# Cross-attention block with a shared expert and top-2 routed experts

A Trainium2 kernel in raw Bass, and a series of changes to it. Each change is traced through the code, then its result is given.

Sixteen token tiles go through an attention part in four groups of four, a shared expert in eight halves, and top-2 routing over sixteen experts; the fp32 operands of many products are split into a high and a low part, and `three` adds three matmuls per such product. Each engine runs its own program and is ordered with the others by counting semaphores, some of which start at 2 so that the first uses of a double buffer pass. Rows are scattered by expert into `xs_dram`, and 47 routed tiles (ROUTED) pass through transposes, an up and a down product, with results stored from the two halves of `yrow` into `ys_dram`. Expert weights come in through two halves of `raw`, and the Pool engine splits them into a ring of four slots, refilling a slot once `ry_full` shows that its expert's tiles are done. At the end the Pool engine gathers two rows per token into `yg`, and the vector engine adds them, weighted, to `x1`.

## The inputs

The reference program's inputs, by name, type and shape:

~~~text
x: float32 [16, 128, 512]
ctx_2048: float32 [16, 128, 512]
L0_xattn_Wh: float32 [4, 128, 128]
L0_xattn_wg_w: float32 [512, 512]
L0_xattn_wo_w: float32 [512, 512]
L0_xattn_gn_gamma: float32 [512]
L0_xattn_gn_beta: float32 [512]
L0_ffn_router_w: float32 [16, 512]
L0_ffn_router_bias: float32 [16]
L0_ffn_Wu: float32 [16, 512, 256]
L0_ffn_Wg: float32 [16, 512, 256]
L0_ffn_Wd: float32 [16, 256, 512]
L0_ffn_Su: float32 [1, 512, 512]
L0_ffn_Sg: float32 [1, 512, 512]
L0_ffn_Sd: float32 [1, 512, 512]
~~~

## The kernel

This version passes the check below. Parts that the changes do not touch are left out, as marked.

~~~python
import numpy as np
from contextlib import ExitStack
import concourse.bass as bass
from concourse import mybir
F32 = mybir.dt.float32
F32R = mybir.dt.float32r
BF16 = mybir.dt.bfloat16
I32 = mybir.dt.int32
U32 = mybir.dt.uint32
ALU = mybir.AluOpType
ACT = mybir.ActivationFunctionType
AX = mybir.AxisListType
P = 128
D = 512
C = D // P
NT = 16
GT = 4
NG = NT // GT
GW = GT * P
E = 16
FE = 256
FC = FE // P
TOPK = 2
ROUTED = (NT * P * TOPK + E * (P - 1)) // P
NSLOT = 4
PIECE = 1024
LN_EPS = 1e-5
GN_EPS = 1e-3
def decay_over_root(heads, s, hd):
    gam = (1.0 - 2.0 ** (-5.0 - np.arange(heads, dtype=np.float32))).astype(np.float32)
    expo = np.arange(s, dtype=np.float32)[None, :] - np.arange(s, dtype=np.float32)[:, None]
    d = np.where(expo[None] <= 0, gam[:, None, None] ** expo[None], np.float32(0.0)).astype(np.float32)
    d = d / np.sqrt(d.sum(axis=-1))[:, None, :]
    return np.ascontiguousarray(d.transpose(2, 0, 1) / np.float32(np.sqrt(hd))).astype(np.float32)
def xattn_moe(nc, x, ctx, wh, wg, wo, gamma, beta, rw, rb, Wu, Wg, Wd, Su, Sg, Sd,
              ident_c, decay_c, before_c, ramp_c, out):
    K = 1024
    xn_dram = nc.dram_tensor("xn_rows", [NT, P, D], F32, kind="Internal").ap()
    xs_dram = nc.dram_tensor("sorted_rows", [(ROUTED + 1) * P, D], F32, kind="Internal").ap()
    ys_dram = nc.dram_tensor("expert_rows", [ROUTED * P, D], F32, kind="Internal").ap()
    room = -(-nc.sbuf_base // 32) * 32
    def sb(name, at, shape, dt=F32):
        return nc.alloc_sbuf_tensor_at(name, [shape[0], int(np.prod(shape[1:]))], dt, offset=room + at)[:, :]
    def view(ap, *dims):
        names = "abcd"[:len(dims)]
        return ap.rearrange(f"p ({' '.join(names)}) -> p {' '.join(names)}", **dict(zip(names, dims)))
    def tensor(name, at, dims, dt=F32, parts=P):
        return view(sb(name, at, [parts, *dims], dt), *dims) if len(dims) > 1 else sb(name, at, [parts, *dims], dt)
# ... lines 49 to 80 left out
    HW = GW // 2
# ... lines 82 to 115 left out
    def small(name, dims, dt=F32, parts=P):
        size = 2 if dt == BF16 else 4
        t = tensor(name, top[0], dims, dt, parts)
        top[0] += -(-int(np.prod(dims)) * size // 32) * 32
        return t
# ... lines 121 to 141 left out
    with es:
        PS = es.enter_context(nc.psum_tensor("PS", [P, 8, D], F32))
        def sem(name):
            return es.enter_context(nc.semaphore(name))
# ... lines 146 to 190 left out
        def three(ps, w_hi, w_lo, m_hi, m_lo, start, stop):
            nc.tensor.matmul(ps, w_hi, m_hi, start=start, stop=False)
            nc.tensor.matmul(ps, w_hi, m_lo, start=False, stop=False)
            return nc.tensor.matmul(ps, w_lo, m_hi, start=False, stop=stop)
        @block.sync
        def _(sp):
            x_v = x.rearrange("b p d -> p b d")
            sp.dma_start(ident[:], ident_c).then_inc(early_in, 16)
            sp.dma_start(xin[:, 0, :], x[0]).then_inc(x_in[0], 16)
            sp.dma_start(wh_sb[:], wh.rearrange("h d e -> d h e")).then_inc(early_in, 16)
            for b in range(1, GT):
                sp.dma_start(xin[:, b, :], x[b]).then_inc(x_in[b], 16)
# ... lines 203 to 215 left out
            def zero_fill(g):
                for k in range(3):
                    sp.dma_start(xs_zero[bass.ds(3 * g + k, 1)].squeeze(0) if not isinstance(g, int) else xs_zero[3 * g + k],
                                 zeros[:].unsqueeze(1).broadcast_to([P, zt, D])).then_inc(zero_done, 16)
# ... lines 220 to 235 left out
            def expert_pieces(e, k0):
                at = (lambda w: w[e]) if isinstance(e, int) else (lambda w: w[bass.ds(e, 1)].squeeze(0))
                srcs = (at(Wu).rearrange("(c p) f -> p c f", p=P), at(Wg).rearrange("(c p) f -> p c f", p=P),
                        at(Wd).rearrange("(c p) f -> p c f", p=P))
                for k, src in enumerate(srcs):
                    slot = (k0 + k) % 2
                    if isinstance(e, int) and 3 * e + k < 2:
                        sp.wait_ge(pieces, 10)
                    else:
                        sp.wait_ge(expert_taken, 3 * e + (k - 1))
                    dst = raw[:, slot, :].rearrange("p (c f) -> p c f", c=src.shape[1])
                    sp.dma_start(dst, src).then_inc(expert_in[slot], 16)
# ... lines 248 to 266 left out
        def _(pool):
            done = [0]
            def split(src, hi, lo):
                nc.gpsimd.tensor_scalar(hi, src, 1.0, 0.0, ALU.mult, ALU.add).then_inc(pool_chain, 1)
                done[0] += 1
                pool.wait_ge(pool_chain, done[0])
                return nc.gpsimd.tensor_tensor(lo, src, hi.bitcast(F32), ALU.subtract)
            static = []
# ... lines 275 to 279 left out
            def load_static(k):
                pool.dma_start(raw[:, k % 2, :].rearrange("p (c f) -> p c f", c=2), static[k][0]).then_inc(piece_in[k % 2], 16)
            load_static(0)
            load_static(1)
            for k, (_, hi, lo, free) in enumerate(static):
                if k == 6:
                    pool.wait_ge(at_ready, 1)
                    pool.wait_ge(vw_full, 2 * GT * NG)
                pool.wait_ge(piece_in[k % 2], 16 * (k // 2 + 1))
                split(raw[:, k % 2, :].rearrange("p (c f) -> p c f", c=2), hi, lo).then_inc(pieces, 1)
                if k + 2 < len(static):
                    pool.wait_ge(pieces, k + 1)
                    load_static(k + 2)
            n_static = len(static)
            pool.wait_ge(pieces, n_static)
            def expert_piece(slot, k, par, nth):
                pool.wait_ge(expert_in[par], 16 * nth)
                return split(raw[:, par, :], ring_hi[:, slot, k, :], ring_hi[:, slot, 3 + k, :]).then_inc(expert_taken, 1)
            pool.wait_ge(z_full, GT * NG)
            for e in range(2):
                for k in range(3):
                    n = 3 * e + k
                    expert_piece(e % NSLOT, k, n % 2, n // 2 + 1)
            pool.wait_ge(pos_ready, 1)
            pool.wait_ge(zero_done, 16 * 3 * NG)
            for j in range(NT):
                pool.wait_ge(stage_in[j % GT], 16 * (j // GT + 1))
                for k in range(TOPK):
                    nc.gpsimd.indirect_dma_start(xs_dram, bass.IndirectOffsetOnAxis(ap=pos[:, k, j:j + 1], axis=0),
                                                 stage[:, j % GT, :], None).then_inc(scattered[j % GT], 16)
            pool.wait_ge(sz_full, NT)
            for e in range(2, NSLOT):
                for k in range(3):
                    n = 3 * e + k
                    expert_piece(e % NSLOT, k, n % 2, n // 2 + 1)
            base = done[0]
            per = 3 * NSLOT
            with pool.Fori(1, E // NSLOT) as r:
                for s in range(NSLOT):
                    last = pool.value_load(ends_i[0:1, bass.ds(NSLOT * r + (s - NSLOT), 1)], min_val=0, max_val=ROUTED)
                    pool.wait_ge(ry_full, last)
                    for k in range(3):
                        n = 3 * s + k
                        pool.wait_ge(expert_in[n % 2], 16 * (per // 2) * r + 16 * (n // 2 + 1))
                        pool.sem_inc(pool_passed, 1)
                        src = raw[:, n % 2, :]
                        hi, lo = ring_hi[:, s, k, :], ring_hi[:, s, 3 + k, :]
                        nc.gpsimd.tensor_scalar(hi, src, 1.0, 0.0, ALU.mult, ALU.add).then_inc(pool_chain, 1)
                        pool.wait_ge(pool_chain, per * r + (n + 1 + base - per))
                        nc.gpsimd.tensor_tensor(lo, src, hi.bitcast(F32), ALU.subtract).then_inc(expert_taken, 1)
            pool.wait_ge(ry_full, ROUTED)
            pool.wait_ge(expert_taken, 3 * E)
            for par in range(2):
                pool.wait_ge(y_stored[par], 16 * ((ROUTED + 1 - par) // 2))
            for j in range(NT):
                if j >= GT:
                    pool.wait_ge(yg_taken, TOPK * (j - GT + 1))
                for k in range(TOPK):
                    nc.gpsimd.indirect_dma_start(yg[:, j % GT, k, :], None, ys_dram,
                                                 bass.IndirectOffsetOnAxis(ap=pos[:, k, j:j + 1], axis=0)).then_inc(yg_in[j % GT], 16)
        @block.scalar
        def _(act):
            for s in (ctxT_ready, vw_done, py_done):
                act.sem_inc(s, 2)
            act.wait_ge(whT_full, 1)
            nc.scalar.copy(whT[:], PS[:, 0, :].rearrange("p (h d) -> p h d", h=C)).then_inc(whT_ready, 1)
# ... lines 346 to 348 left out
            nc.scalar.copy(rwT[:], PS[:, 4, 0:C * E].rearrange("p (c e) -> p c e", c=C)).then_inc(rwT_ready, 1)
            with act.Fori(0, NG) as g:
                act.wait_ge(var1, g + 1)
                nc.scalar.activation(std[:], var_eps[:], ACT.Sqrt).then_inc(std1, 1)
# ... lines 353 to 366 left out
            def x2_copy(g, o):
                for b in range(GT):
                    act.wait_ge(py_full, o + b + 1)
                    dst = x2T[:, g, :, b * P:(b + 1) * P] if isinstance(g, int) else x2T[:, bass.ds(g, 1), :, b * P:(b + 1) * P].squeeze(1)
                    nc.scalar.copy(dst, PS[:, 4 + b % 2, :].rearrange("p (c t) -> p c t", c=C)).then_inc(py_done, 1)
            def lgT_copy(o):
                act.wait_ge(py_full, o + 1)
                nc.scalar.copy(lgT[:], PS[0:E, 4, :]).then_inc(py_done, 1)
            def lg_copy(g, o):
                act.wait_ge(py_full, o + 1)
                dst = logits[:, GT * g:GT * g + GT, :] if isinstance(g, int) else logits[:, bass.ds(GT * g, GT), :]
                nc.scalar.copy(dst, PS[:, 5, 0:GT * E].rearrange("p (b e) -> p b e", b=GT)).then_inc(py_done, 1)
            def attend(g, first):
                o = 0 if first else 10 * g - 6
                act.wait_ge(var2, g + 1)
                nc.scalar.activation(std[:], var_eps[:], ACT.Sqrt).then_inc(std2, 1)
                act.wait_ge(nmr_ready, g + 1)
                for b in range(GT):
                    nc.scalar.activation(yn[:, b, :].rearrange("p (h d) -> p h d", h=C), PS[:, 0:4, b * P:(b + 1) * P],
                                         ACT.Identity, bias=nmr[:, b:b + 1], scale=rstd[:, b:b + 1]).then_inc(yn_ready, 1)
                if not first:
                    x2_copy(g - 1, o)
                    o = o + 4
                else:
                    act.wait_ge(late_in, 16 * 7)
                for c in range(C):
                    act.wait_ge(py_full, o + c + 1)
                    nc.scalar.activation(ya[:, c, :], PS[:, 4 + c % 2, :], ACT.Identity,
                                         bias=bet_c[:, c:c + 1], scale=gam_c[:, c:c + 1]).then_inc(py_done, 1)
                for c in range(C):
                    act.wait_ge(m_ready, C * g + (c + 1))
                    src = gate[:, g, c, :] if first else gate[:, bass.ds(g, 1), c, :].squeeze(1)
                    nc.scalar.copy(mT_hi[:, c, :], src).then_inc(mhi_ready, 1)
                if not first:
                    lgT_copy(o + 4)
                    lg_copy(g - 1, o + 5)
                act.wait_ge(var3, g + 1)
                nc.scalar.activation(std[:], var_eps[:], ACT.Sqrt).then_inc(std3, 1)
            act.wait_ge(zero_done, 16 * 3 * NG)
            attend(0, True)
            with act.Fori(1, NG) as g:
                attend(g, False)
            o = 10 * NG - 6
            x2_copy(NG - 1, o)
            lgT_copy(o + 4)
            lg_copy(NG - 1, o + 5)
            def shared_half(k, g, h):
                src = x2T[:, bass.ds(g, 1), :, h * HW:(h + 1) * HW].squeeze(1)
                act.wait_ge(sh_full, C * k)
                nc.scalar.copy(sx_hi[:], src).then_inc(sxhi_ready, 1)
                def hi(f):
                    act.wait_ge(sprod_ready, C * k + (f + 3))
                    nc.scalar.copy(shT_hi[:, f, :], s_prod[:, f % 2, :]).then_inc(shhi_ready, 1)
                for f in range(C):
                    act.wait_ge(sh_full, C * k + (f + 1))
                    nc.scalar.activation(s_silu[:, f % 2, :], PS[:, f % 2, 0:HW], ACT.Silu).then_inc(ssilu_ready, 1)
                    if f:
                        hi(f - 1)
                hi(C - 1)
            act.wait_ge(max_sub, 1)
            nc.scalar.activation(expl[:], tmp[:], ACT.Exp).then_inc(exp_ready, 1)
            act.wait_ge(m_split, C * NG)
            act.wait_ge(z_full, GT * NG)
            act.wait_ge(py_done, 2 + 10 * NG)
            with act.Fori(0, NG) as g:
                for h in range(2):
                    shared_half(2 * g + h, g, h)
            def load_xs(t, b):
                act.dma_start(xs[:, b, :], xs_dram[bass.ds(t * P, P), :] if not isinstance(t, int) else xs_dram[t * P:(t + 1) * P, :]
                              ).then_inc(xs_in[b], 16)
            def x_hi(n, par):
                act.wait_ge(rx_full, n + 1)
                nc.scalar.copy(xsT_hi[:, par], PS[:, par, :].rearrange("p (c t) -> p c t", c=C)).then_inc(rxhi_ready, 1)
            def silu(n, par):
                act.wait_ge(ug_full, n + 1)
                nc.scalar.activation(r_silu[:, par, :], PS[:, 2 + par, 0:FE], ACT.Silu).then_inc(rsilu_ready, 1)
            def h_hi(n, par):
                act.wait_ge(rh_full, n + 1)
                nc.scalar.copy(rhT_hi[:, par], PS[:, 4, 0:FE].rearrange("p (c t) -> p c t", c=FC)).then_inc(rhhi_ready, 1)
            def y_out(n, par, stored):
                if not isinstance(stored, int) or stored > 0:
                    act.wait_ge(y_stored[par], stored)
                act.wait_ge(ry_full, n + 1)
                nc.scalar.copy(yrow[:, par, :], PS[:, 6 + par, :]).then_inc(ry_ready, 1)
                act.wait_ge(ry_ready, n + 1)
                dst = ys_dram[n * P:(n + 1) * P, :] if isinstance(n, int) else ys_dram[bass.ds(n * P, P), :]
                act.dma_start(dst, yrow[:, par, :]).then_inc(y_stored[par], 16)
            for b in range(GT):
                act.wait_ge(scattered[b], 32 * NG)
            act.wait_ge(sz_full, NT)
            for t in range(4):
                load_xs(t, t)
            x_hi(0, 0)
            x_hi(1, 1)
            silu(0, 0)
            def step(i, k, stored):
                par = k % 2
                if stored is not None:
                    y_out(i - 1, 1 - par, stored)
                x_hi(i + 2, par)
                if not isinstance(i, int) or i + 4 <= ROUTED:
                    load_xs(i + 4, k)
                h_hi(i, par)
                silu(i + 1, 1 - par)
            for i in range(4):
                step(i, i, None if i == 0 else 16 * ((i - 1) // 2))
            last = (ROUTED - 3) // 4
            with act.Fori(1, last) as q:
                for k in range(4):
                    step(4 * q + k, k, 32 * q + 16 * ((k - 1) // 2))
            for i in range(4 * last, ROUTED - 1):
                step(i, i % 4, 16 * ((i - 1) // 2))
            i = ROUTED - 1
            y_out(i - 1, (i - 1) % 2, 16 * ((i - 1) // 2))
            h_hi(i, i % 2)
            y_out(i, i % 2, 16 * (i // 2))
        @block.vector
        def _(dve):
            ticks = [0]
            def pass_on():
                dve.sem_inc(dve_passed, 1)
            def link(ins, plain=False):
                ticks[0] = ticks[0] + 1
                ins.then_inc(dve_chain, 1)
                dve.wait_ge(dve_chain, ticks[0])
                if plain:
                    pass_on()
            for s in (x_split, z_taken, sprod_ready, sh_split, rx_split):
                dve.sem_inc(s, 2)
            nc.vector.memset(zeros[:], 0.0).then_inc(zero_ready, 1)
            nc.vector.memset(ones[:], 1.0)
            link(nc.vector.memset(scores[:], 0.0))
            dve.wait_ge(gram_hi_ready, 1)
            nc.vector.tensor_tensor(gram_lo[:], PS[:, 1, :].rearrange("p (h d) -> p h d", h=C),
                                    gram_hi[:].bitcast(F32), ALU.subtract).then_inc(gram_ready, 1)
            def normal(srcs, eps, var_sem, std_sem, n, n_std):
                for b, src in enumerate(srcs):
                    i = nc.vector.bn_stats(stats[:, b, :], src)
                link(i, plain=True)
                for b in range(GT):
                    i = nc.vector.bn_aggr(mv[:, b, :], stats[:, b, :])
                link(i)
                nc.vector.tensor_scalar(var_eps[:], mv[:, :, 1], eps, None, ALU.add).then_inc(var_sem, 1)
                dve.wait_ge(std_sem, n_std)
                return nc.vector.reciprocal(rstd[:], std[:])
            base = ticks[0]
            per = 4
            with dve.Fori(0, NG) as g:
# ... lines 515 to 521 left out
                for b in range(GT):
                    dve.wait_ge(hi_ready, GT * g + (b + 1))
                    nc.vector.tensor_tensor(xhT_lo[:, :, b * P:(b + 1) * P], PS[:, b % 2, :].rearrange("p (c t) -> p c t", c=C),
                                            xhT_hi[:, :, b * P:(b + 1) * P].bitcast(F32), ALU.subtract).then_inc(x_split, 1)
                for h in range(C):
                    dve.wait_ge(q_full, C * g + (h + 1))
                    nc.vector.tensor_copy(qT[:, h, :], PS[:, 4, :]).then_inc(q_ready, 1)
                dve.wait_ge(s_full, g + 1)
                ins = nc.vector.tensor_tensor(scores[:], PS[:, 7, :].rearrange("p (h s) -> p h s", h=C), scores[:], ALU.add)
                ins.then_inc(s_taken, 1)
                dve.wait_ge(s_taken, g + 1)
                link(nc.vector.tensor_copy(rowv[:, 0:1], scores[:, 0, 0:1]))
            ticks[0] = base + per * NG
            dve.wait_ge(late_in, 16 * 7)
            link(nc.vector.tensor_tensor(scores[:], scores[:], decay[:], ALU.mult))
            link(nc.vector.scalar_tensor_tensor(scores[:], scores[:], -1.0, scores[:], ALU.mult, ALU.max))
            nc.vector.tensor_scalar(scores[:], scores[:], 1.0, None, ALU.max).then_inc(at_ready, 1)
            def attend(g, first):
                dve.wait_ge(o_full, g + 1)
                link(normal([PS[:, 0:4, b * P:(b + 1) * P] for b in range(GT)], GN_EPS, var2, std2, g, g + 1))
                nc.vector.scalar_tensor_tensor(nmr[:], mv[:, :, 0], -1.0, rstd[:], ALU.mult, ALU.mult).then_inc(nmr_ready, 1)
                gt = [gate[:, g, c, :] if first else gate[:, bass.ds(g, 1), c, :].squeeze(1) for c in range(C)]
                o = 2 + (0 if first else 10 * g - 2)
                for c in range(C):
                    dve.wait_ge(py_done, o + (c + 1))
                    nc.vector.tensor_tensor(gt[c], ya[:, c, :], gt[c], ALU.mult).then_inc(m_ready, 1)
                for c in range(C):
                    dve.wait_ge(mhi_ready, C * g + (c + 1))
                    nc.vector.tensor_tensor(mT_lo[:, c, :], gt[c], mT_hi[:, c, :].bitcast(F32), ALU.subtract).then_inc(m_split, 1)
                if first:
                    for k in range(NG):
                        dve.wait_ge(again_in[k], 16)
                rows = [x1[:, b, :] if first else x1[:, bass.ds(GT * g + b, 1), :].squeeze(1) for b in range(GT)]
                for b in range(GT):
                    dve.wait_ge(z_full, GT * g + (b + 1))
                    nc.vector.tensor_tensor(rows[b], PS[:, 6 + b % 2, :], rows[b], ALU.add).then_inc(z_taken, 1)
                dve.wait_ge(z_taken, GT * g + (GT + 2))
                pass_on()
                link(normal(rows, LN_EPS, var3, std3, g, g + 1))
                for b in range(GT):
                    if not first:
                        dve.wait_ge(xn_stored[b], 16 * g)
                        dve.wait_ge(py_full, 10 * g - 6 + (b + 1))
                    nc.vector.tensor_scalar(xn[:, b, :], rows[b], mv[:, b, 0:1], rstd[:, b:b + 1],
                                            ALU.subtract, ALU.mult).then_inc(xn_ready, 1)
# ... lines 567 to 574 left out
            def bc_t(v):
                return v.unsqueeze(1).broadcast_to([P, NT, E])
            def bc_e(v):
                return v.unsqueeze(2).broadcast_to([P, NT, E])
# ... lines 579 to 616 left out
            nc.vector.tensor_copy(ends_i[:], ends[0:1, :])
            link(nc.vector.tensor_tensor(tcmp[:], ends[0:1, :].unsqueeze(1).broadcast_to([1, ROUTED, E]),
                                         ramp[0:1, 0:ROUTED].unsqueeze(2).broadcast_to([1, ROUTED, E]), ALU.is_le))
            link(nc.vector.tensor_reduce(tab_f[:], tcmp[:], AX.X, ALU.add))
            link(nc.vector.tensor_scalar(tab_f[:], tab_f[:], float(E - 1), None, ALU.min))
            link(nc.vector.tensor_copy(tab_e[:], tab_f[:]))
            nc.vector.tensor_scalar(tab_s[:], tab_e[:], NSLOT - 1, None, ALU.bitwise_and).then_inc(tab_ready, 1)
            def shared_half(k, g, h):
                src = x2T[:, bass.ds(g, 1), :, h * HW:(h + 1) * HW].squeeze(1)
                dve.wait_ge(sxhi_ready, k + 1)
                nc.vector.tensor_tensor(sx_lo[:], src, sx_hi[:].bitcast(F32), ALU.subtract).then_inc(sx_split, 1)
                def lo(f):
                    dve.wait_ge(shhi_ready, C * k + (f + 1))
                    nc.vector.tensor_tensor(shT_lo[:, f, :], s_prod[:, f % 2, :], shT_hi[:, f, :].bitcast(F32),
                                            ALU.subtract).then_inc(sh_split, 1)
                for f in range(C):
                    dve.wait_ge(ssilu_ready, C * k + (f + 1))
                    dve.wait_ge(sh_split, C * k + (f + 1))
                    nc.vector.tensor_tensor(s_prod[:, f % 2, :], PS[:, f % 2, HW:2 * HW], s_silu[:, f % 2, :], ALU.mult).then_inc(sprod_ready, 1)
                    if f:
                        lo(f - 1)
                lo(C - 1)
                for b in range(2):
                    dve.wait_ge(sz_full, 2 * k + (b + 1))
                    row = x1[:, bass.ds(GT * g + (2 * h + b), 1), :].squeeze(1)
                    nc.vector.tensor_tensor(row, PS[:, 2 + b, :], row, ALU.add).then_inc(sz_taken, 1)
            with dve.Fori(0, NG) as g:
                for h in range(2):
                    shared_half(2 * g + h, g, h)
            def x_lo(n, par):
                dve.wait_ge(rxhi_ready, n + 1)
                nc.vector.tensor_tensor(xsT_lo[:, par], PS[:, par, :].rearrange("p (c t) -> p c t", c=C),
                                        xsT_hi[:, par].bitcast(F32), ALU.subtract).then_inc(rx_split, 1)
            def prod(n, par):
                dve.wait_ge(rsilu_ready, n + 1)
                nc.vector.tensor_tensor(r_prod[:, par, :], PS[:, 2 + par, FE:2 * FE], r_silu[:, par, :], ALU.mult).then_inc(rprod_ready, 1)
            def h_lo(n, par):
                dve.wait_ge(rhhi_ready, n + 1)
                nc.vector.tensor_tensor(rhT_lo[:, par], PS[:, 4, 0:FE].rearrange("p (c t) -> p c t", c=FC),
                                        rhT_hi[:, par].bitcast(F32), ALU.subtract).then_inc(rh_split, 1)
            x_lo(0, 0)
            x_lo(1, 1)
            prod(0, 0)
            with dve.Fori(0, (ROUTED - 1) // 2) as q:
                for par in range(2):
                    i = 2 * q + par
                    x_lo(i + 2, par)
                    h_lo(i, par)
                    prod(i + 1, 1 - par)
            h_lo(ROUTED - 1, (ROUTED - 1) % 2)
            dve.wait_ge(sz_taken, NT)
            with dve.Fori(0, NG) as g:
                for b in range(GT):
                    dve.wait_ge(yg_in[b], 32 * g + 32)
                    row = x1[:, bass.ds(GT * g + b, 1), :].squeeze(1)
                    for k in range(TOPK):
                        ins = nc.vector.scalar_tensor_tensor(row, yg[:, b, k, :], wts[:, k, bass.ds(GT * g + b, 1)], row, ALU.mult, ALU.add)
                        if k == 0:
                            ins.then_inc(yg_taken, 1)
                            dve.wait_ge(yg_taken, 2 * GT * g + (2 * b + 1))
                    ins.then_inc(yg_taken, 1)
                    dve.wait_ge(yg_taken, 2 * GT * g + (2 * b + 2))
                    dve.sem_inc(out_ready, 1)
        @block.tensor
        def _(pe):
            def transposes(bank, srcs, width=P):
                for c, s in enumerate(srcs):
                    ins = nc.tensor.transpose(PS[:, bank, c * width:(c + 1) * width], s, ident[0:s.shape[0], 0:s.shape[0]])
                return ins
            pe.wait_ge(early_in, 32)
            transposes(0, [wh_sb[:, h, :] for h in range(C)]).then_inc(whT_full, 1)
            pe.wait_ge(whT_ready, 1)
            for h in range(C):
                ins = nc.tensor.matmul(PS[:, 1, h * P:(h + 1) * P], whT[:, h, :], whT[:, h, :], start=True, stop=True)
            ins.then_inc(gram_full, 1)
            pe.wait_ge(late_in, 16 * 7)
# ... lines 693 to 695 left out
            with pe.Fori(0, NG) as g:
                for b in range(GT):
                    pe.wait_ge(xh_ready, GT * g + (b + 1))
                    pe.wait_ge(x_split, GT * g + (b + 1))
                    transposes(b % 2, [xin[:, b, c * P:(c + 1) * P] for c in range(C)]).then_inc(px_full, 1)
                for b in range(GT):
                    pe.wait_ge(c_in[b], 16 * g + 16)
                    pe.wait_ge(ctxT_ready, GT * g + (b + 1))
                    transposes(2 + b % 2, [cin[:, b, c * P:(c + 1) * P] for c in range(C)]).then_inc(pc_full, 1)
                pe.wait_ge(x_split, GT * g + (2 + GT))
                pe.wait_ge(ctxT_ready, GT * g + (2 + GT))
                def q_mm(h):
                    pe.wait_ge(q_ready, C * g + h)
                    three(PS[:, 4, :], gram_hi[:, h, :], gram_lo[:, h, :], xhT_hi[:, h, :], xhT_lo[:, h, :],
                          True, True).then_inc(q_full, 1)
                def s_mm(h):
                    pe.wait_ge(q_ready, C * g + (h + 1))
                    if h == 0:
                        pe.wait_ge(s_taken, g)
                    for b in range(GT):
                        ins = nc.tensor.matmul(PS[:, 7, h * P:(h + 1) * P], ctxT[:, b, h, :], qT[:, h, b * P:(b + 1) * P],
                                               start=(b == 0), stop=(b == GT - 1))
                    if h == C - 1:
                        ins.then_inc(s_full, 1)
                def v_mm(b):
                    pe.wait_ge(vw_done, 2 * GT * g + (b + 1))
                    for h in range(C):
                        ins = nc.tensor.matmul(PS[:, 5 + b % 2, h * P:(h + 1) * P], ctxT[:, b, h, :], wh_sb[:, h, :],
                                               start=True, stop=True)
                    ins.then_inc(vw_full, 1)
                q_mm(0)
# ... lines 727 to 739 left out
            def x2_transposes(g, o):
                for b in range(GT):
                    pe.wait_ge(xn_ready, GT * g + (b + 1))
                    pe.wait_ge(py_done, o + (b + 1))
                    transposes(4 + b % 2, [xn[:, b, c * P:(c + 1) * P] for c in range(C)]).then_inc(py_full, 1)
            def logits_mm(g, o):
                pe.wait_ge(py_done, o + 1)
                for c in range(C):
                    src = x2T[:, g, c, :] if isinstance(g, int) else x2T[:, bass.ds(g, 1), c, :].squeeze(1)
                    ins = nc.tensor.matmul(PS[0:E, 4, :], rwT[:, c, :], src, start=(c == 0), stop=(c == C - 1))
                ins.then_inc(py_full, 1)
            def logits_turn(o):
                pe.wait_ge(py_done, o + 2)
                pe.sem_inc(pe_passed, 1)
                transposes(5, [lgT[:, b * P:(b + 1) * P] for b in range(GT)], E).then_inc(py_full, 1)
            def attend(g, first):
                o = 0 if first else 10 * g - 6
                pe.wait_ge(yn_ready, GT * g)
                for h in range(C):
                    v = vals[:, h, GT * g:GT * g + GT, :] if first else vals[:, h, bass.ds(GT * g, GT), :]
                    ins = nc.tensor.matmul(PS[:, h, :].rearrange("p (b d) -> p b d", b=GT), scores[:, h, :], v, start=True, stop=True)
                ins.then_inc(o_full, 1)
                if not first:
                    x2_transposes(g - 1, o)
                    o = o + 4
                pe.wait_ge(yn_ready, GT * g + GT)
                for c in range(C):
                    pe.wait_ge(py_done, o + (c + 1))
                    transposes(4 + c % 2, [yn[:, b, c * P:(c + 1) * P] for b in range(GT)]).then_inc(py_full, 1)
                if not first:
                    pe.wait_ge(py_done, o + 2)
                    logits_mm(g - 1, o + 4)
                pe.wait_ge(m_split, C * g + C)
                for b in range(GT):
                    pe.wait_ge(z_taken, GT * g + (b + 1))
                    for c in range(C):
                        ins = three(PS[:, 6 + b % 2, :], mT_hi[:, c, b * P:(b + 1) * P], mT_lo[:, c, b * P:(b + 1) * P],
                                    wo_hi[:, c, :], wo_lo[:, c, :], c == 0, c == C - 1)
                    ins.then_inc(z_full, 1)
                if not first:
                    logits_turn(o + 5)
# ... lines 781 to 791 left out
            def ranks():
                pe.wait_ge(both_ready, 1)
                R = PS[:, 4, 0:NT * E].rearrange("p (t e) -> p t e", t=NT)
                nc.tensor.matmul(R, before[:], both[:], start=True, stop=False)
                for t in range(NT - 1):
                    nc.tensor.matmul(R[:, t + 1:NT, :], ones[:], both[:, t:t + 1, :].broadcast_to([P, NT - 1 - t, E]),
                                     start=False, stop=(t == NT - 2))
                for t in range(NT):
                    ins = nc.tensor.matmul(PS[:, 4, NT * E:NT * E + E], ones[:], both[:, t, :], start=(t == 0), stop=(t == NT - 1))
                ins.then_inc(rank_full, 1)
            pe.wait_ge(yn_ready, GT * NG)
            pe.wait_ge(pieces, 10)
            ranks()
            with pe.Fori(0, NG) as g:
                for h in range(2):
                    k = 2 * g + h
                    pe.wait_ge(sx_split, k + 1)
                    for f in range(C):
                        pe.wait_ge(sprod_ready, C * k + (f + 1))
                        for part, (w_hi, w_lo) in enumerate(((su_hi, su_lo), (sg_hi, sg_lo))):
                            for c in range(C):
                                ins = three(PS[:, f % 2, part * HW:(part + 1) * HW], w_hi[:, c, f * P:(f + 1) * P],
                                            w_lo[:, c, f * P:(f + 1) * P], sx_hi[:, c, :], sx_lo[:, c, :], c == 0, c == C - 1)
                        ins.then_inc(sh_full, 1)
                    pe.wait_ge(sz_taken, 2 * k)
                    for f in range(C):
                        pe.wait_ge(sh_split, C * k + (f + 3))
                        for b in range(2):
                            ins = three(PS[:, 2 + b, :], shT_hi[:, f, b * P:(b + 1) * P], shT_lo[:, f, b * P:(b + 1) * P],
                                        sd_hi[:, f, :], sd_lo[:, f, :], f == 0, f == C - 1)
                            if f == C - 1:
                                ins.then_inc(sz_full, 1)
            def x_turn(n, par, b, loads):
                pe.wait_ge(xs_in[b], loads)
                pe.wait_ge(rx_split, n + 1)
                transposes(par, [xs[:, b, c * P:(c + 1) * P] for c in range(C)]).then_inc(rx_full, 1)
            def up(n, par, e, slot):
                pe.wait_ge(expert_taken, 3 * e + 2)
                pe.wait_ge(rx_split, n + 3)
                W = ring_hi[:, bass.ds(slot, 1), :, :].squeeze(1)
                ps = PS[:, 2 + par, :].rearrange("p (a f) -> p a f", a=2)
                for c in range(C):
                    hi = W[:, 0:2, c * FE:(c + 1) * FE]
                    lo = W[:, 3:5, c * FE:(c + 1) * FE]
                    ins = three(ps, xsT_hi[:, par, c, :], xsT_lo[:, par, c, :], hi, lo, c == 0, c == C - 1)
                ins.then_inc(ug_full, 1)
            def h_turn(n, par):
                pe.wait_ge(rprod_ready, n + 1)
                pe.wait_ge(rh_split, n)
                transposes(4, [r_prod[:, par, c * P:(c + 1) * P] for c in range(FC)]).then_inc(rh_full, 1)
            def down(n, par, e, slot):
                pe.wait_ge(expert_taken, 3 * e + 3)
                pe.wait_ge(rh_split, n + 1)
                if par is not None:
                    pass
                W = ring_hi[:, bass.ds(slot, 1), :, :].squeeze(1)
                for f in range(FC):
                    ins = three(PS[:, 6 + par, :], rhT_hi[:, par, f, :], rhT_lo[:, par, f, :],
                                W[:, 2, f * D:(f + 1) * D], W[:, 5, f * D:(f + 1) * D], f == 0, f == FC - 1)
                ins.then_inc(ry_full, 1)
            def tile_weights(n):
                at = (lambda t: t[0:1, n:n + 1]) if isinstance(n, int) else (lambda t: t[0:1, bass.ds(n, 1)])
                return (pe.value_load(at(tab_e), min_val=0, max_val=E - 1),
                        pe.value_load(at(tab_s), min_val=0, max_val=NSLOT - 1))
            def step(i, par, b, loads):
                x_turn(i + 2, par, b, loads)
                h_turn(i, par)
                e, slot = tile_weights(i + 1)
                up(i + 1, 1 - par, e, slot)
                e, slot = tile_weights(i)
                if not isinstance(i, int) or i >= 2:
                    pe.wait_ge(ry_ready, i - 1)
                down(i, par, e, slot)
            pe.wait_ge(tab_ready, 1)
            pe.wait_ge(sz_taken, NT)
            x_turn(0, 0, 0, 16)
            x_turn(1, 1, 1, 16)
            up(0, 0, *tile_weights(0))
            step(0, 0, 2, 16)
            step(1, 1, 3, 16)
            n_full = (ROUTED - 1 - 2) // 4
            with pe.Fori(0, n_full) as q:
                for k in range(4):
                    step(4 * q + (2 + k), k % 2, k, 16 * q + 32)
            for i in range(2 + 4 * n_full, ROUTED - 1):
                step(i, i % 2, (i + 2) % 4, 16 * ((i + 2) // 4 + 1))
            i = ROUTED - 1
            h_turn(i, i % 2)
            pe.wait_ge(ry_ready, i - 1)
            down(i, i % 2, *tile_weights(i))
_INS = {"x": "x", "ctx_2048": "ctx", "L0_xattn_Wh": "wh", "L0_xattn_wg_w": "wg", "L0_xattn_wo_w": "wo",
# ... lines 883 to 885 left out
def shape_constants():
    import ml_dtypes
    return {
        "ident_c": np.eye(P, dtype=np.float32),
        "decay_c": decay_over_root(C, P, P),
        "before_c": np.triu(np.ones((P, P), np.float32), 1).astype(ml_dtypes.bfloat16),
        "ramp_c": np.tile(np.arange(ROUTED + 1, dtype=np.float32), (P, 1)),
    }
def kernel(**inputs):
# ... lines 895 to 902 left out
    for name, a in arrays.items():
        args[name[3:]] = nc.dram_tensor(name, a.shape, mybir.dt.from_np(a.dtype), kind="ExternalInput").ap()
    out = nc.dram_tensor("out_rows", (NT, P, D), F32, kind="ExternalOutput").ap()
# ... lines 906 to 909 left out
~~~

## The check

Each version is built for the chip and then run in the instruction-level simulator with its race detector on. The run must end, and the outputs must be finite and agree with the reference within bounds. A version can fail by a data race (a PSUM bank conflict among them), a semaphore race, a deadlock, NaN or inf, wrong values, a read of memory that it has not written, or a refusal by the build. The simulator fills memory that was never written with NaN and refuses most reads of bytes that still belong to an earlier tile.

## Change 1, to the kernel above

~~~diff
--- before.py
+++ after.py
@@ -317,7 +317,7 @@
             with pool.Fori(1, E // NSLOT) as r:
                 for s in range(NSLOT):
                     last = pool.value_load(ends_i[0:1, bass.ds(NSLOT * r + (s - NSLOT), 1)], min_val=0, max_val=ROUTED)
-                    pool.wait_ge(ry_full, last)
+                    pool.wait_ge(ry_full, last + 1)
                     for k in range(3):
                         n = 3 * s + k
                         pool.wait_ge(expert_in[n % 2], 16 * (per // 2) * r + 16 * (n // 2 + 1))
~~~

The change makes the Pool loop wait for one more count of ry_full, `last + 1`, before it refills a slot of the weight ring. Two things are to be checked: whether ry_full can reach `last + 1` for every value of ends_i that the loop loads, and whether the tensor engine can finish that further tile with only the experts already in ring_hi.

`down` adds one to `ry_full` per tile and is called for tiles 0 to 46, which gives ROUTED = 47. The loop runs r = 1..3 and s = 0..3, so it loads `ends_i` at e0 = 0..11. `tcmp` and `tab_f` make `tab_e[n]` the number of ends that are at most n, capped at 15, so `last` is the tile count of experts 0 to e0. By the sizing in ROUTED, twelve experts fill at most (4096 + 12 * 127) // 128 = 43 tiles. The wait asks for 44 or less, which the count reaches.

At this wait experts up to e0 + 3 are split, and `expert_taken` is 3 * (e0 + 4). Count `last + 1` needs `down(last)`, and `step` puts `up` of tile last + 1 ahead of it. Their waits, `3 * e + 3` and `3 * e + 2`, are met for every e up to e0 + 3. So the three resident experts must own two tiles between them. Two of them with one token each suffice, and 4096 assignments over 16 experts average 256 apiece; this margin comes from the routing, not from the waits. The tensor engine goes on, and the slot is refilled after its last reader.

Verdict: it passes the check.

Result: the version passed the check.

## Change 2, to the kernel above

~~~diff
--- before.py
+++ after.py
@@ -631,7 +631,8 @@
                                             ALU.subtract).then_inc(sh_split, 1)
                 for f in range(C):
                     dve.wait_ge(ssilu_ready, C * k + (f + 1))
-                    dve.wait_ge(sh_split, C * k + (f + 1))
+                    if f >= 2:
+                        dve.wait_ge(sh_split, C * k + (f - 1))
                     nc.vector.tensor_tensor(s_prod[:, f % 2, :], PS[:, f % 2, HW:2 * HW], s_silu[:, f % 2, :], ALU.mult).then_inc(sprod_ready, 1)
                     if f:
                         lo(f - 1)
@@ -750,7 +751,7 @@
                 ins.then_inc(py_full, 1)
             def logits_turn(o):
                 pe.wait_ge(py_done, o + 2)
-                pe.sem_inc(pe_passed, 1)
+                pe.wait_ge(early_in, 32)
                 transposes(5, [lgT[:, b * P:(b + 1) * P] for b in range(GT)], E).then_inc(py_full, 1)
             def attend(g, first):
                 o = 0 if first else 10 * g - 6
@@ -815,7 +816,7 @@
                         ins.then_inc(sh_full, 1)
                     pe.wait_ge(sz_taken, 2 * k)
                     for f in range(C):
-                        pe.wait_ge(sh_split, C * k + (f + 3))
+                        pe.wait_ge(sh_split, C * k + (f + 1))
                         for b in range(2):
                             ins = three(PS[:, 2 + b, :], shT_hi[:, f, b * P:(b + 1) * P], shT_lo[:, f, b * P:(b + 1) * P],
                                         sd_hi[:, f, :], sd_lo[:, f, :], f == 0, f == C - 1)
~~~

The change rewrites the sh_split waits ahead of the s_prod writes and the shared down matmuls, and replaces an increment of pe_passed by a wait on early_in. Two things are to be checked: whether shT_lo[:, f, :] is written when the sh_split wait before its matmuls passes, and whether both readers of s_prod[:, f % 2, :] are done before the vector engine rewrites it.

`dve.sem_inc(s, 2)` starts `sh_split` at 2, and each `lo(f)` adds one. Before the down matmuls of f the tensor engine waits for `C * k + (f + 1)`, which asks for 4k + f - 1 splits, while `shT_lo[:, f, :]` is split 4k + f + 1. In half 0 the wait at f = 0 passes on the starting value. That read is unordered, but it stands behind the 24 matmuls of up group f = 3.

On the vector engine f = 1 ends with `lo(0)`, which reads `s_prod[:, 0, :]`, and the product of f = 2 rewrites it next. The scalar engine's `hi(0)` is done, because `lo(0)` waited on `shhi_ready`. For `lo(0)` itself `sh_split` would have to be 3; the new wait at k = 0, f = 2 asks for 1. `ssilu_ready` follows from up group 2, which of the products needs only that of f = 0. The Trainium skill (VectorE: DVE Perf Modes) calls the drain a start-to-start gap and no fence. The product needs one Silu after group 2, so it should precede the `shT_lo` read: a data race on `s_prod`.

Verdict: it fails with a data race.

Result: the version failed with a data race.

~~~text
RaceCondition: Single-core race (core 0)
WRITE(s_prod_85) without proper synchronization with prior op READ(s_prod_85) which is DVE instruction #323, but this WRITE is only synchronized with DVE instructions through #321.
Prior Instruction I-1988 : DVE TensorTensor wait:S[shhi_ready]>=R[DVE_tmp_1979] out=[dt.float32r@shT_lo_83_set:[[1024, 128], [1, 256]]] in=[dt.float32@s_prod_85_set:[[512, 128], [1, 256]], dt.float32@shT_hi_82_set:[[1024, 128], [1, 256]]] op=AluOpType.subtract  update:S[sh_split]++1
Current Instruction I-1993 : DVE TensorTensor wait:S[sh_split]>=R[DVE_tmp_1979] out=[dt.float32@s_prod_85_set:[[512, 128], [1, 256]]] in=[dt.float32@PS_set+256:[[4096, 128], [1, 256]], dt.float32@s_silu_84_set:[[512, 128], [1, 256]]] op=AluOpType.mult  update:S[sprod_ready]++1
~~~

## Change 3, to the kernel above

~~~diff
--- before.py
+++ after.py
@@ -333,7 +333,7 @@
                 pool.wait_ge(y_stored[par], 16 * ((ROUTED + 1 - par) // 2))
             for j in range(NT):
                 if j >= GT:
-                    pool.wait_ge(yg_taken, TOPK * (j - GT + 1))
+                    pool.wait_ge(yg_taken, j - GT + 1)
                 for k in range(TOPK):
                     nc.gpsimd.indirect_dma_start(yg[:, j % GT, k, :], None, ys_dram,
                                                  bass.IndirectOffsetOnAxis(ap=pos[:, k, j:j + 1], axis=0)).then_inc(yg_in[j % GT], 16)
@@ -443,9 +443,7 @@
             def h_hi(n, par):
                 act.wait_ge(rh_full, n + 1)
                 nc.scalar.copy(rhT_hi[:, par], PS[:, 4, 0:FE].rearrange("p (c t) -> p c t", c=FC)).then_inc(rhhi_ready, 1)
-            def y_out(n, par, stored):
-                if not isinstance(stored, int) or stored > 0:
-                    act.wait_ge(y_stored[par], stored)
+            def y_out(n, par):
                 act.wait_ge(ry_full, n + 1)
                 nc.scalar.copy(yrow[:, par, :], PS[:, 6 + par, :]).then_inc(ry_ready, 1)
                 act.wait_ge(ry_ready, n + 1)
@@ -459,27 +457,32 @@
             x_hi(0, 0)
             x_hi(1, 1)
             silu(0, 0)
-            def step(i, k, stored):
-                par = k % 2
-                if stored is not None:
-                    y_out(i - 1, 1 - par, stored)
+            def step(i, par, b, first, load):
+                if not first:
+                    if not isinstance(i, int) or i >= 3:
+                        act.wait_ge(y_stored[1 - par], 8 * i - (24 if par else 16) + (0 if isinstance(i, int) else 0))
+                    y_out(i - 1, 1 - par)
                 x_hi(i + 2, par)
-                if not isinstance(i, int) or i + 4 <= ROUTED:
-                    load_xs(i + 4, k)
+                if load:
+                    load_xs(i + 4, b)
                 h_hi(i, par)
                 silu(i + 1, 1 - par)
-            for i in range(4):
-                step(i, i, None if i == 0 else 16 * ((i - 1) // 2))
-            last = (ROUTED - 3) // 4
-            with act.Fori(1, last) as q:
+                return None
+            step(0, 0, 0, True, True)
+            step(1, 1, 1, False, True)
+            step(2, 0, 2, False, True)
+            step(3, 1, 3, False, True)
+            with act.Fori(1, (ROUTED - 7) // 4 + 1) as q:
                 for k in range(4):
-                    step(4 * q + k, k, 32 * q + 16 * ((k - 1) // 2))
-            for i in range(4 * last, ROUTED - 1):
-                step(i, i % 4, 16 * ((i - 1) // 2))
+                    step(4 * q + k, k % 2, k, False, True)
+            for i in range(4 * ((ROUTED - 7) // 4 + 1), ROUTED - 1):
+                step(i, i % 2, i % 4, False, i + 4 <= ROUTED)
             i = ROUTED - 1
-            y_out(i - 1, (i - 1) % 2, 16 * ((i - 1) // 2))
+            act.wait_ge(y_stored[(i - 1) % 2], 16 * ((i - 1) // 2))
+            y_out(i - 1, (i - 1) % 2)
             h_hi(i, i % 2)
-            y_out(i, i % 2, 16 * (i // 2))
+            act.wait_ge(y_stored[i % 2], 16 * (i // 2))
+            y_out(i, i % 2)
         @block.vector
         def _(dve):
             ticks = [0]
~~~

The change sets a new yg_taken count for the Pool gathers and restructures the scalar engine's routed steps, with the y_stored waits moved out of y_out. Two things are to be checked: whether both rows of yg[:, j % GT] have been consumed when a gather rewrites them, and whether each y_stored count covers the last store from the half of yrow that y_out overwrites.

For tile t the vector engine adds one to `yg_taken` after it uses row 0 and one after row 1, so both rows are consumed at 2t + 2. Gather j rewrites the rows of tile j - 4, which takes a count of 2 * (j - 3). The new wait asks for `j - GT + 1`: 1 at j = 4, when row 1 of tile 0 can still be in use. That is a fault, but the gathers stand behind `pool.wait_ge(ry_full, ROUTED)`, after all routed tiles.

In `step(i, ...)` the call `y_out(i - 1, 1 - par)` overwrites the half of `yrow` last stored for tile i - 3. That half has then had (i - 1) // 2 stores of 16 counts each. Even i needs 8i - 16, which the line gives. Odd i needs 8i - 8, and the line gives 8i - 24.

At `step(3, 1, 3, False, True)` the wait on `y_stored[0]` is therefore for 0 where 16 is needed. The store of tile 0 was started in step 1; `ry_ready` covers only the copy into `yrow`, and the end of the DMA's read is told by `y_stored[0]`. `y_out(2, 0)` writes `yrow[:, 0, :]` under that read: a data race.

Verdict: it fails with a data race.

Result: the version failed with a data race.

~~~text
RaceCondition: Single-core race (core 0)
WRITE(yrow_111) without proper synchronization with prior op READ(yrow_111) that updates y_stored0 to 16, but this WRITE only waited on y_stored0 >= 0. The prior op is SDMA packets on HWDGE queue of Activation (qActDynamicHW) engines 0,1,2,3,4,5,6,7,8,9,10,11,12,13,14,15 (#5 on engine 0).
Prior Instruction I-1339 : ACT DMACopy wait:S[ry_ready]>=1 out=[dt.float32@expert_rows_set:[[512, 128], [1, 512]]] in=[dt.float32@yrow_111_set:[[1024, 128], [1, 512]]] queue=qActDynamicHW mode=Copy oob_is_err=True cce_op=AluOpType.bypass single_packet=False ant_dge_precooked=True  update:S[y_stored0]+=16
Current Instruction I-1360 : ACT TensorCopy wait:S[ry_full]>=3 out=[dt.float32@yrow_111_set:[[1024, 128], [1, 512]]] in=[dt.float32@PS_set+3072:[[4096, 128], [1, 512]]]  update:S[ry_ready]++1
~~~

## Change 4, on top of change 1

~~~diff
--- before.py
+++ after.py
@@ -327,7 +327,7 @@
                         nc.gpsimd.tensor_scalar(hi, src, 1.0, 0.0, ALU.mult, ALU.add).then_inc(pool_chain, 1)
                         pool.wait_ge(pool_chain, per * r + (n + 1 + base - per))
                         nc.gpsimd.tensor_tensor(lo, src, hi.bitcast(F32), ALU.subtract).then_inc(expert_taken, 1)
-            pool.wait_ge(ry_full, ROUTED)
+            pool.wait_ge(ry_full, ROUTED + 1)
             pool.wait_ge(expert_taken, 3 * E)
             for par in range(2):
                 pool.wait_ge(y_stored[par], 16 * ((ROUTED + 1 - par) // 2))
@@ -412,7 +412,7 @@
             lg_copy(NG - 1, o + 5)
             def shared_half(k, g, h):
                 src = x2T[:, bass.ds(g, 1), :, h * HW:(h + 1) * HW].squeeze(1)
-                act.wait_ge(sh_full, C * k)
+                act.wait_ge(sh_full, C * k + 1)
                 nc.scalar.copy(sx_hi[:], src).then_inc(sxhi_ready, 1)
                 def hi(f):
                     act.wait_ge(sprod_ready, C * k + (f + 3))
~~~

The change raises two waits by one: the Pool engine's final wait on ry_full, and the scalar engine's wait on sh_full before it copies sx_hi. Two things are to be checked: whether ry_full reaches `ROUTED + 1` by the end of the routed tiles, and whether sh_full can reach `C * k + 1` before the sx_hi copy of half k has been made.

`y_out` waits for `n + 1` on `ry_full` before it reads tile n, so the semaphore counts finished tiles. `down` is called for tiles 0 to 46 and supplies 47. The Pool engine's last wait on `ry_full` asks for `ROUTED + 1` = 48, one more than the tiles give. It stands after the expert loop, so this fault lies behind the other.

`sh_full` counts up groups, four per half. In half 0 the scalar engine now waits for 1 before its copy into `sx_hi`. The first increment comes from the tensor engine's group f = 0, which stands after `pe.wait_ge(sx_split, k + 1)`. `sx_split` is raised when the vector engine writes `sx_lo`, and that waits for `sxhi_ready` to be 1. `sxhi_ready` is raised by the copy that the scalar engine is holding back. Each of the three counts is 0, each wait asks for 1, and the circle is closed.

The others stop behind it. The Pool engine has split two experts, leaving `expert_taken` at 6, and waits for `sz_full` to reach 16; the SP queue needs 7 before piece 2 of expert 2. The program deadlocks.

Verdict: it deadlocks.

Result: the version deadlocked.

~~~text
DeadlockException: Deadlock detected!
simulate(): machine quiescent with 5 timeline(s) still parked — deadlock:
  Core 0: PE waits for DVE, DVE waits for ACT, ACT waits for PE.
  The program has branches, so an instruction said to be still to come may never run.
  Core 0: PE is stuck at I-4423 (FusedRegOps, just before kernel.py:192): sx_split (Sem179) is 0 and must be >= 1. DVE I-1978 (TensorTensor, kernel.py:627) would add 1, but comes 1 instruction after I-4387, where DVE is stuck; 1 more instruction would add to it.
  Core 0: DVE is stuck at I-4387 (FusedRegOps, just before kernel.py:627): sxhi_ready (Sem178) is 0 and must be >= 1. ACT I-1247 (TensorCopy, kernel.py:416) would add 1, but comes 2 instructions after I-4360, where ACT is stuck; 1 more instruction would add to it.
[cut]
~~~

## Change 5, on top of change 1

~~~diff
--- before.py
+++ after.py
@@ -327,7 +327,7 @@
                         nc.gpsimd.tensor_scalar(hi, src, 1.0, 0.0, ALU.mult, ALU.add).then_inc(pool_chain, 1)
                         pool.wait_ge(pool_chain, per * r + (n + 1 + base - per))
                         nc.gpsimd.tensor_tensor(lo, src, hi.bitcast(F32), ALU.subtract).then_inc(expert_taken, 1)
-            pool.wait_ge(ry_full, ROUTED)
+            pool.wait_ge(ry_full, ROUTED + 1)
             pool.wait_ge(expert_taken, 3 * E)
             for par in range(2):
                 pool.wait_ge(y_stored[par], 16 * ((ROUTED + 1 - par) // 2))
@@ -412,13 +412,13 @@
             lg_copy(NG - 1, o + 5)
             def shared_half(k, g, h):
                 src = x2T[:, bass.ds(g, 1), :, h * HW:(h + 1) * HW].squeeze(1)
-                act.wait_ge(sh_full, C * k)
+                act.wait_ge(sh_full, C * k + 1)
                 nc.scalar.copy(sx_hi[:], src).then_inc(sxhi_ready, 1)
                 def hi(f):
                     act.wait_ge(sprod_ready, C * k + (f + 3))
                     nc.scalar.copy(shT_hi[:, f, :], s_prod[:, f % 2, :]).then_inc(shhi_ready, 1)
                 for f in range(C):
-                    act.wait_ge(sh_full, C * k + (f + 1))
+                    act.wait_ge(sh_full, C * k + (f + 2))
                     nc.scalar.activation(s_silu[:, f % 2, :], PS[:, f % 2, 0:HW], ACT.Silu).then_inc(ssilu_ready, 1)
                     if f:
                         hi(f - 1)
@@ -446,7 +446,7 @@
             def y_out(n, par, stored):
                 if not isinstance(stored, int) or stored > 0:
                     act.wait_ge(y_stored[par], stored)
-                act.wait_ge(ry_full, n + 1)
+                act.wait_ge(ry_full, n + 2)
                 nc.scalar.copy(yrow[:, par, :], PS[:, 6 + par, :]).then_inc(ry_ready, 1)
                 act.wait_ge(ry_ready, n + 1)
                 dst = ys_dram[n * P:(n + 1) * P, :] if isinstance(n, int) else ys_dram[bass.ds(n * P, P), :]
@@ -491,8 +491,10 @@
                 dve.wait_ge(dve_chain, ticks[0])
                 if plain:
                     pass_on()
-            for s in (x_split, z_taken, sprod_ready, sh_split, rx_split):
+            for s in (x_split, z_taken, sprod_ready, sh_split, rx_split, sz_taken):
                 dve.sem_inc(s, 2)
+            for s in (q_ready, s_taken, rh_split):
+                dve.sem_inc(s, 1)
             nc.vector.memset(zeros[:], 0.0).then_inc(zero_ready, 1)
             nc.vector.memset(ones[:], 1.0)
             link(nc.vector.memset(scores[:], 0.0))
@@ -529,7 +531,7 @@
                 dve.wait_ge(s_full, g + 1)
                 ins = nc.vector.tensor_tensor(scores[:], PS[:, 7, :].rearrange("p (h s) -> p h s", h=C), scores[:], ALU.add)
                 ins.then_inc(s_taken, 1)
-                dve.wait_ge(s_taken, g + 1)
+                dve.wait_ge(s_taken, g + 2)
                 link(nc.vector.tensor_copy(rowv[:, 0:1], scores[:, 0, 0:1]))
             ticks[0] = base + per * NG
             dve.wait_ge(late_in, 16 * 7)
@@ -664,7 +666,7 @@
                     h_lo(i, par)
                     prod(i + 1, 1 - par)
             h_lo(ROUTED - 1, (ROUTED - 1) % 2)
-            dve.wait_ge(sz_taken, NT)
+            dve.wait_ge(sz_taken, NT + 2)
             with dve.Fori(0, NG) as g:
                 for b in range(GT):
                     dve.wait_ge(yg_in[b], 32 * g + 32)
@@ -683,6 +685,8 @@
                 for c, s in enumerate(srcs):
                     ins = nc.tensor.transpose(PS[:, bank, c * width:(c + 1) * width], s, ident[0:s.shape[0], 0:s.shape[0]])
                 return ins
+            for s in (sh_full, ry_full):
+                pe.sem_inc(s, 1)
             pe.wait_ge(early_in, 32)
             transposes(0, [wh_sb[:, h, :] for h in range(C)]).then_inc(whT_full, 1)
             pe.wait_ge(whT_ready, 1)
@@ -705,7 +709,7 @@
                 pe.wait_ge(x_split, GT * g + (2 + GT))
                 pe.wait_ge(ctxT_ready, GT * g + (2 + GT))
                 def q_mm(h):
-                    pe.wait_ge(q_ready, C * g + h)
+                    pe.wait_ge(q_ready, C * g + (h + 1))
                     three(PS[:, 4, :], gram_hi[:, h, :], gram_lo[:, h, :], xhT_hi[:, h, :], xhT_lo[:, h, :],
                           True, True).then_inc(q_full, 1)
                 def s_mm(h):
@@ -813,7 +817,7 @@
                                 ins = three(PS[:, f % 2, part * HW:(part + 1) * HW], w_hi[:, c, f * P:(f + 1) * P],
                                             w_lo[:, c, f * P:(f + 1) * P], sx_hi[:, c, :], sx_lo[:, c, :], c == 0, c == C - 1)
                         ins.then_inc(sh_full, 1)
-                    pe.wait_ge(sz_taken, 2 * k)
+                    pe.wait_ge(sz_taken, 2 * k + 2)
                     for f in range(C):
                         pe.wait_ge(sh_split, C * k + (f + 3))
                         for b in range(2):
@@ -837,13 +841,11 @@
                 ins.then_inc(ug_full, 1)
             def h_turn(n, par):
                 pe.wait_ge(rprod_ready, n + 1)
-                pe.wait_ge(rh_split, n)
+                pe.wait_ge(rh_split, n + 1)
                 transposes(4, [r_prod[:, par, c * P:(c + 1) * P] for c in range(FC)]).then_inc(rh_full, 1)
             def down(n, par, e, slot):
                 pe.wait_ge(expert_taken, 3 * e + 3)
-                pe.wait_ge(rh_split, n + 1)
-                if par is not None:
-                    pass
+                pe.wait_ge(rh_split, n + 2)
                 W = ring_hi[:, bass.ds(slot, 1), :, :].squeeze(1)
                 for f in range(FC):
                     ins = three(PS[:, 6 + par, :], rhT_hi[:, par, f, :], rhT_lo[:, par, f, :],
@@ -863,7 +865,7 @@
                     pe.wait_ge(ry_ready, i - 1)
                 down(i, par, e, slot)
             pe.wait_ge(tab_ready, 1)
-            pe.wait_ge(sz_taken, NT)
+            pe.wait_ge(sz_taken, NT + 2)
             x_turn(0, 0, 0, 16)
             x_turn(1, 1, 1, 16)
             up(0, 0, *tile_weights(0))
~~~

The change gives sh_full, ry_full, sz_taken, q_ready, s_taken and rh_split initial increments and raises a set of waits on them. Two things are to be checked: whether the q_ready and s_taken waits in s_mm guarantee that qT[:, h, :] is written and bank 7 of PS has been read, and whether every wait on ry_full counts finished tiles correctly from its initial value.

`dve.sem_inc(s, 1)` starts `q_ready` and `s_taken` at 1. In `s_mm(0)` the wait `s_taken` >= g passes with g - 1 reads of bank 7. The tensor engine has first waited for `x_split` to be 4g + 6, though, and from its start of 2 that takes all four splits of group g. The vector engine makes those after group g - 1's wait for g + 1, which is g reads, so bank 7 is ordered.

`q_ready` is 1 plus the copies into `qT`. `s_mm(h)` waits for `C * g + (h + 1)`, met by 4g + h copies, while head h is copy 4g + h + 1. For h = 3 the wait in `q_mm(3)` asks for the same 4g + 4 and adds nothing: both pass with heads 0 to 2 copied. The copy into `qT[:, 3, :]` waits on `q_full` from `q_mm(3)`, which orders it with that product and not with `s_mm(3)`.

`ry_full` starts at 1, so `last + 1`, `ROUTED + 1` and `n + 2` stand for `last`, 47 and n + 1 tiles; these are right. What remains is `s_mm(3)` reading `qT[:, 3, :]` with no order against the copy that writes it: a data race on `qT`.

Verdict: it fails with a data race.

Result: the version failed with a data race.

~~~text
RaceCondition: Single-core race (core 0)
WRITE(qT_52) without proper synchronization with prior op READ(qT_52) which is PE instruction #85, but this WRITE is only synchronized with PE instructions through #76.
Prior Instruction I-2433 :  PE Matmult wait:S[q_ready]>=R[PE_tmp_2330] out=[dt.float32@PS_set+3968:[[4096, 128], [1, 128]]] in=[dt.float32@qT_52_set+1536:[[2048, 128], [1, 128]], dt.float32@ctxT_53_set+384:[[2048, 128], [1, 128]]] start_tensor_calc=True stop_tensor_calc=False tile_size=(128, 128) tile_position=(0, 0) 
Current Instruction I-1615 : DVE TensorCopy wait:S[q_full]>=R[DVE_tmp_1591] out=[dt.float32@qT_52_set+1536:[[2048, 128], [1, 512]]] in=[dt.float32@PS_set+2048:[[4096, 128], [1, 512]]]  update:S[q_ready]++1
~~~

## Change 6, on top of change 1

~~~diff
--- before.py
+++ after.py
@@ -327,7 +327,7 @@
                         nc.gpsimd.tensor_scalar(hi, src, 1.0, 0.0, ALU.mult, ALU.add).then_inc(pool_chain, 1)
                         pool.wait_ge(pool_chain, per * r + (n + 1 + base - per))
                         nc.gpsimd.tensor_tensor(lo, src, hi.bitcast(F32), ALU.subtract).then_inc(expert_taken, 1)
-            pool.wait_ge(ry_full, ROUTED)
+            pool.wait_ge(ry_full, ROUTED + 1)
             pool.wait_ge(expert_taken, 3 * E)
             for par in range(2):
                 pool.wait_ge(y_stored[par], 16 * ((ROUTED + 1 - par) // 2))
@@ -412,13 +412,13 @@
             lg_copy(NG - 1, o + 5)
             def shared_half(k, g, h):
                 src = x2T[:, bass.ds(g, 1), :, h * HW:(h + 1) * HW].squeeze(1)
-                act.wait_ge(sh_full, C * k)
+                act.wait_ge(sh_full, C * k + 1)
                 nc.scalar.copy(sx_hi[:], src).then_inc(sxhi_ready, 1)
                 def hi(f):
                     act.wait_ge(sprod_ready, C * k + (f + 3))
                     nc.scalar.copy(shT_hi[:, f, :], s_prod[:, f % 2, :]).then_inc(shhi_ready, 1)
                 for f in range(C):
-                    act.wait_ge(sh_full, C * k + (f + 1))
+                    act.wait_ge(sh_full, C * k + (f + 2))
                     nc.scalar.activation(s_silu[:, f % 2, :], PS[:, f % 2, 0:HW], ACT.Silu).then_inc(ssilu_ready, 1)
                     if f:
                         hi(f - 1)
@@ -446,7 +446,7 @@
             def y_out(n, par, stored):
                 if not isinstance(stored, int) or stored > 0:
                     act.wait_ge(y_stored[par], stored)
-                act.wait_ge(ry_full, n + 1)
+                act.wait_ge(ry_full, n + 2)
                 nc.scalar.copy(yrow[:, par, :], PS[:, 6 + par, :]).then_inc(ry_ready, 1)
                 act.wait_ge(ry_ready, n + 1)
                 dst = ys_dram[n * P:(n + 1) * P, :] if isinstance(n, int) else ys_dram[bass.ds(n * P, P), :]
@@ -491,8 +491,10 @@
                 dve.wait_ge(dve_chain, ticks[0])
                 if plain:
                     pass_on()
-            for s in (x_split, z_taken, sprod_ready, sh_split, rx_split):
+            for s in (x_split, z_taken, sprod_ready, sh_split, rx_split, sz_taken):
                 dve.sem_inc(s, 2)
+            for s in (q_ready, s_taken, rh_split):
+                dve.sem_inc(s, 1)
             nc.vector.memset(zeros[:], 0.0).then_inc(zero_ready, 1)
             nc.vector.memset(ones[:], 1.0)
             link(nc.vector.memset(scores[:], 0.0))
@@ -529,7 +531,7 @@
                 dve.wait_ge(s_full, g + 1)
                 ins = nc.vector.tensor_tensor(scores[:], PS[:, 7, :].rearrange("p (h s) -> p h s", h=C), scores[:], ALU.add)
                 ins.then_inc(s_taken, 1)
-                dve.wait_ge(s_taken, g + 1)
+                dve.wait_ge(s_taken, g + 2)
                 link(nc.vector.tensor_copy(rowv[:, 0:1], scores[:, 0, 0:1]))
             ticks[0] = base + per * NG
             dve.wait_ge(late_in, 16 * 7)
@@ -664,7 +666,7 @@
                     h_lo(i, par)
                     prod(i + 1, 1 - par)
             h_lo(ROUTED - 1, (ROUTED - 1) % 2)
-            dve.wait_ge(sz_taken, NT)
+            dve.wait_ge(sz_taken, NT + 2)
             with dve.Fori(0, NG) as g:
                 for b in range(GT):
                     dve.wait_ge(yg_in[b], 32 * g + 32)
@@ -683,6 +685,8 @@
                 for c, s in enumerate(srcs):
                     ins = nc.tensor.transpose(PS[:, bank, c * width:(c + 1) * width], s, ident[0:s.shape[0], 0:s.shape[0]])
                 return ins
+            for s in (sh_full, ry_full):
+                pe.sem_inc(s, 1)
             pe.wait_ge(early_in, 32)
             transposes(0, [wh_sb[:, h, :] for h in range(C)]).then_inc(whT_full, 1)
             pe.wait_ge(whT_ready, 1)
@@ -705,13 +709,13 @@
                 pe.wait_ge(x_split, GT * g + (2 + GT))
                 pe.wait_ge(ctxT_ready, GT * g + (2 + GT))
                 def q_mm(h):
-                    pe.wait_ge(q_ready, C * g + h)
+                    pe.wait_ge(q_ready, C * g + (h + 1))
                     three(PS[:, 4, :], gram_hi[:, h, :], gram_lo[:, h, :], xhT_hi[:, h, :], xhT_lo[:, h, :],
                           True, True).then_inc(q_full, 1)
                 def s_mm(h):
-                    pe.wait_ge(q_ready, C * g + (h + 1))
+                    pe.wait_ge(q_ready, C * g + (h + 2))
                     if h == 0:
-                        pe.wait_ge(s_taken, g)
+                        pe.wait_ge(s_taken, g + 1)
                     for b in range(GT):
                         ins = nc.tensor.matmul(PS[:, 7, h * P:(h + 1) * P], ctxT[:, b, h, :], qT[:, h, b * P:(b + 1) * P],
                                                start=(b == 0), stop=(b == GT - 1))
@@ -754,7 +758,8 @@
                 transposes(5, [lgT[:, b * P:(b + 1) * P] for b in range(GT)], E).then_inc(py_full, 1)
             def attend(g, first):
                 o = 0 if first else 10 * g - 6
-                pe.wait_ge(yn_ready, GT * g)
+                if not first:
+                    pe.wait_ge(yn_ready, GT * g)
                 for h in range(C):
                     v = vals[:, h, GT * g:GT * g + GT, :] if first else vals[:, h, bass.ds(GT * g, GT), :]
                     ins = nc.tensor.matmul(PS[:, h, :].rearrange("p (b d) -> p b d", b=GT), scores[:, h, :], v, start=True, stop=True)
@@ -841,9 +846,7 @@
                 transposes(4, [r_prod[:, par, c * P:(c + 1) * P] for c in range(FC)]).then_inc(rh_full, 1)
             def down(n, par, e, slot):
                 pe.wait_ge(expert_taken, 3 * e + 3)
-                pe.wait_ge(rh_split, n + 1)
-                if par is not None:
-                    pass
+                pe.wait_ge(rh_split, n + 2)
                 W = ring_hi[:, bass.ds(slot, 1), :, :].squeeze(1)
                 for f in range(FC):
                     ins = three(PS[:, 6 + par, :], rhT_hi[:, par, f, :], rhT_lo[:, par, f, :],
@@ -863,7 +866,7 @@
                     pe.wait_ge(ry_ready, i - 1)
                 down(i, par, e, slot)
             pe.wait_ge(tab_ready, 1)
-            pe.wait_ge(sz_taken, NT)
+            pe.wait_ge(sz_taken, NT + 2)
             x_turn(0, 0, 0, 16)
             x_turn(1, 1, 1, 16)
             up(0, 0, *tile_weights(0))
~~~

The change gives six semaphores initial increments, raises a set of waits on them, and skips the first yn_ready wait in attend. Two things are to be checked: whether the tensor engine writes banks 2 and 3 of PS in the shared half only after the previous half's sums were taken, and whether h_turn writes bank 4 only after h_lo has read the previous tile there.

`sz_taken` starts at 2 and gains one per row sum. `pe.wait_ge(sz_taken, 2 * k)` therefore passes with 2k - 2 sums, those of halves up to k - 2. The next wait covers half k - 1: `sh_split` starts at 2, and `C * k + (f + 3)` at f = 0 takes 4k + 1 splits, the last being `lo(0)` of half k. On the vector engine the two sums of half k - 1 come first, then `sx_lo`, two products and `lo(0)`. The Trainium skill (PSUM — Partial Sum Buffer) has that queue as strict FIFO, so banks 2 and 3 have been read.

`rh_split` starts at 1, and `h_turn(n)` waits for n, which is n - 1 splits. Step n - 1 has ended with `down(n - 1)`, which waited for n + 1: 1 plus `h_lo(0)` to `h_lo(n - 1)`. Each `h_lo` waits on `rhhi_ready`, so both readers of bank 4 are done.

The other counts fit. `C * k + 1` on `sh_full` is 4k groups, so half 0 is not held. `ry_full` ends at 48. `q_mm` and `s_mm` ask for h and h + 1 copies of the group. The skipped `yn_ready` wait asked for 0.

Verdict: it passes the check.

Result: the version passed the check.
